# Startup load order, a separate semaphore for the weights, and the place of the second coefficient load in the first blend strip

A Trainium2 kernel in raw Bass, reviewed for correctness before it was run.

## The reference

~~~python
import numpy as np
import jax
import jax.numpy as jnp
def _softmax(x, axis=-1):
    return jax.nn.softmax(x, axis=axis)
def _gelu(x):
    return jax.nn.gelu(x, approximate=True)
def _silu(x):
    return jax.nn.silu(x)
def _sigmoid(x):
    return jax.nn.sigmoid(x)
def _layernorm(x, axis=-1, eps=1e-5):
    m = jnp.mean(x, axis=axis, keepdims=True)
    v = jnp.var(x, axis=axis, keepdims=True)
    return (x - m) / jnp.sqrt(v + eps)
def _scatter_add(tgt, idx, src, axis=0):
    return tgt.at[idx].add(src)
def _segment_sum(src, seg, n):
    return jax.ops.segment_sum(src, seg, n)
kernel_name = 'mk_conv_seq_d1_conv_nchw256_150d15'
def setup_inputs(seed: int = 0):
    np.random.seed(seed)
    _w = jnp.asarray
    def _rec_inputs():
        import jax
        import jax.numpy as jnp
        _gk = jax.random.key(seed)
        x = -7.109e-05 + 0.9999 * jax.random.normal(jax.random.fold_in(_gk, 1), (4, 256, 256, 256), jnp.float32)
        return x
    x = _rec_inputs()
    def _L0_conv_setup():
        import jax, jax.numpy as jnp
        from jax import lax
        import numpy as np
        K = 3
        def _hamming2d():
            return jnp.asarray(np.outer(np.hamming(K), np.hamming(K)), dtype=jnp.float32)
        key = jax.random.key(seed)
        k1, k2, k3 = jax.random.split(key, 3)
        B, C, H, W = (4, 256, 256, 256)
        comp = 64
        x = jax.random.normal(k1, (B, C, H, W), dtype=jnp.float32)
        w_comp = jax.random.normal(k2, (comp, C), dtype=jnp.float32) * np.sqrt(2.0 / (C + comp))
        w_gen = jax.random.normal(k3, (K * K, comp, 3, 3), dtype=jnp.float32) * 0.001
        b_gen = jnp.zeros((K * K,), dtype=jnp.float32)
        return {'x': x, 'w_comp': w_comp, 'w_gen': w_gen, 'b_gen': b_gen}
    _L0_conv_all = _L0_conv_setup()
    _L0_conv_in = {k: v for k, v in _L0_conv_all.items() if k in ('w_comp', 'w_gen', 'b_gen', )}
    del _L0_conv_all
    return {
        "x": x,
        "L0_conv_w_comp": _L0_conv_in["w_comp"],
        "L0_conv_w_gen": _L0_conv_in["w_gen"],
        "L0_conv_b_gen": _L0_conv_in["b_gen"],
    }
def reference(x, L0_conv_w_comp, L0_conv_w_gen, L0_conv_b_gen):
    import jax
    import jax.numpy as jnp
    def _L0_conv_ref(x, w_comp, w_gen, b_gen):
        import jax, jax.numpy as jnp
        from jax import lax
        import numpy as np
        K = 3
        def _hamming2d():
            return jnp.asarray(np.outer(np.hamming(K), np.hamming(K)), dtype=jnp.float32)
        B, C, H, W = x.shape
        KK = K * K
        compressed = jnp.einsum('bchw,oc->bohw', x, w_comp)
        logits = lax.conv_general_dilated(compressed, w_gen, window_strides=(1, 1), padding='SAME', dimension_numbers=('NCHW', 'OIHW', 'NCHW')) + b_gen[None, :, None, None]
        kw = jax.nn.softmax(logits, axis=1)
        kw = kw.reshape(B, H, W, K, K) * _hamming2d()
        kw = kw / (kw.sum(axis=(-1, -2), keepdims=True) + 1e-08)
        kw = jnp.transpose(kw, (0, 3, 4, 1, 2)).reshape(B, KK, H, W)
        pad = K // 2
        xp = jnp.pad(x, ((0, 0), (0, 0), (pad, pad), (pad, pad)), mode='reflect')
        agg = jnp.zeros_like(x)
        for i in range(K):
            for j in range(K):
                agg = agg + xp[:, :, i:i + H, j:j + W] * kw[:, i * K + j][:, None]
        highpass = x - agg
        return x + highpass
    def _gn(v, G=32, eps=1e-5):
        B_, C_, H_, W_ = v.shape
        g = v.reshape(B_, G, C_ // G, H_, W_)
        m = jnp.mean(g, axis=(2, 3, 4), keepdims=True)
        s = jnp.var(g, axis=(2, 3, 4), keepdims=True)
        return ((g - m) / jnp.sqrt(s + eps)).reshape(v.shape)
    def _ln_c(v, eps=1e-6):
        m = jnp.mean(v, axis=1, keepdims=True)
        s = jnp.var(v, axis=1, keepdims=True)
        return (v - m) / jnp.sqrt(s + eps)
    def _ln_t(v, eps=1e-5):
        m = jnp.mean(v, axis=-1, keepdims=True)
        s = jnp.var(v, axis=-1, keepdims=True)
        return (v - m) / jnp.sqrt(s + eps)
    def _to_tokens(v):
        B_, C_, H_, W_ = v.shape
        return v.reshape(B_, C_, H_ * W_).transpose(0, 2, 1)
    def _from_tokens(t, like):
        B_, C_, H_, W_ = like.shape
        return t.transpose(0, 2, 1).reshape(B_, C_, H_, W_)
    x = _L0_conv_ref(x, L0_conv_w_comp, L0_conv_w_gen, L0_conv_b_gen)
    return x
_drawn_inputs = setup_inputs
def setup_inputs(seed=0):
    import zlib
    import numpy as np
    out = dict(_drawn_inputs(seed))
    spreads = {'L0_conv_b_gen': (0.0, 0.8)}
    factors = {'L0_conv_w_comp': 8.0, 'L0_conv_w_gen': 8.0}
    for name, (base, spread) in spreads.items():
        noise = np.random.default_rng([zlib.crc32(name.encode()), seed]).standard_normal(out[name].shape)
        drawn = base * np.exp(spread * noise) if base else spread * noise
        out[name] = jnp.asarray(drawn.astype(out[name].dtype))
    for name, factor in factors.items():
        out[name] = (out[name] * factor).astype(out[name].dtype)
    return out
~~~

## The kernel before

This version passed the check below.

~~~python
import numpy as np
import concourse.bass as bass
import concourse.mybir as mybir
from concourse.alu_op_type import AluOpType as ALU
B, C, H, W = 4, 256, 256, 256
COMP = 64
K = 3
KK = K * K
P = 128
CH = C // P
WH = W // P
TILE_ROWS = 8
SLOTS = 4
UNIT_ROWS = TILE_ROWS * SLOTS
UNITS = H // UNIT_ROWS
TILES = H // TILE_ROWS
BLOCK_ROWS = 16
BLOCKS = H // BLOCK_ROWS
SLOTS_OF_SUMS = BLOCK_ROWS + 2
JK = K * KK
TAPS = K * JK
TAP_COLS = 512 - (BLOCK_ROWS - 1) * JK & ~1
CHUNK = 128
CHUNKS = (H // P) * (W // CHUNK)
SR, PC = 16, 12
TR = 9
IC = PC + 2
IPIX = TR * IC
TILED = 2
REACH = [0, SR - TR]
IR = TILED * TR
STRIPS = H // SR
PATCHES = -(-W // PC)
PAIRS = PATCHES // 2
PAIR_COLS = 2 * PC
LAST_COLS = W - (PAIRS - 1) * PAIR_COLS
KW_PITCH = PATCHES * PC
PARTS = 3
UNIT_COUNT = STRIPS * CH
PAIR_COUNT = UNIT_COUNT * PAIRS
BAND_COUNT = STRIPS * PAIRS
assert STRIPS * SR == H and IR == SR + 2 and IPIX <= P and CH == 2 and PAIRS % 2 == 1
assert TILED * TR * PAIR_COLS <= 512 and SLOTS_OF_SUMS * JK <= 512
NUMBERS = ["eps", "-2", "-1", "0", "2"]
def constants():
    ident = np.eye(P)
    from_left = np.eye(P, k=1)
    from_right = np.eye(P, k=-1)
    carry_left = np.zeros((P, P))
    carry_left[P - 1, 0] = 1
    carry_right = np.zeros((P, P))
    carry_right[0, P - 1] = 1
    spread = np.zeros((P, K, P))
    mask = np.zeros((P, TILED, TR, 2, PC))
    for r in range(TR):
        for s in range(IC):
            for phase in range(K):
                for part in range(PARTS):
                    spread[part * KK + (r - phase) % K * K + s % K, phase, r * IC + s] = 1
            for tile in range(TILED):
                for y in range(TR):
                    for z in range(PC):
                        i = tile * TR + r - REACH[tile] - y
                        mask[r * IC + s, tile, y, :, z] = 0 <= i < K and 0 <= s - z < K
    window = np.broadcast_to(np.outer(np.hamming(K), np.hamming(K)).reshape(-1), (P, KK))
    values = np.broadcast_to([1e-8 if n == "eps" else float(n) for n in NUMBERS], (P, len(NUMBERS)))
    return np.concatenate([ident, from_left, from_right, carry_left, carry_right,
                           spread.reshape(P, -1), mask.reshape(P, -1), window, values],
                          1).astype(np.float32)
def build(nc, ctx, x, w_comp, w_gen, b_gen, const, out, images=B):
    f32, bf16 = mybir.dt.float32, mybir.dt.bfloat16
    ACT = mybir.ActivationFunctionType
    AX = mybir.AxisListType
    def sb(name, shape, dt=f32):
        return ctx.enter_context(nc.sbuf_tensor(name, shape, dt))
    def sem(name):
        return ctx.enter_context(nc.semaphore(name))
    planes = nc.dram_tensor("planes", (images, KK, H, W), f32).ap()
    coefs = nc.dram_tensor("coefs", (images, PARTS * KK, H, W), bf16).ap()
    reread = planes.rearrange("n k h w -> n (k h w)").rearrange("n (h q) -> n h q", q=W * KK)
    x_rows = [sb(f"x_rows{c}", [P, CH * TILE_ROWS * W]) for c in range(CH)]
    patch_rows = [sb(f"patch_rows{c}", [P, PATCHES * IR * IC]) for c in range(CH)]
    tiles = [t[:, 0:CH * TILE_ROWS * W].rearrange("p (c h w) -> p c h w", c=CH, h=TILE_ROWS)
             for t in (*x_rows, *patch_rows)]
    halves = [t[:].rearrange("p (h w) -> p h w", h=SR) for t in x_rows]
    patches = [t[:].rearrange("p (q o) -> p q o", q=PATCHES) for t in patch_rows]
    first_row = sb("first_row", [P, CH, W])
    kw = sb("kw_strip", [P, SR, KW_PITCH], bf16)
    out_rows = [sb(f"out_rows{c}", [P, SR, W]) for c in range(CH)]
    const_sb = sb("const_sb", [P, const.shape[1]])
    spread_sb = sb("spread_sb", [P, K, P], bf16)
    comp_sb = sb("comp_sb", [COMP, C])
    gen_sb = sb("gen_sb", [COMP, TAPS])
    bias_sb = sb("bias_sb", [P, KK])
    taps_sb = sb("taps_sb", [P, CH, TAP_COLS])
    rowsum = sb("rowsum", [P, WH, UNIT_ROWS, JK])
    carry = [sb(f"carry{par}", [P, WH, JK]) for par in range(2)]
    logits = sb("logits", [P, WH * UNIT_ROWS, KK])
    top = sb("top", [P, WH * UNIT_ROWS])
    total = sb("total", [P, WH * UNIT_ROWS])
    scale = sb("scale", [P, WH * UNIT_ROWS])
    probs = sb("probs", [P, WH, KK, UNIT_ROWS])
    map_rows = sb("map_rows", [K * UNIT_ROWS, K, W])
    turned = [sb(f"turned{j}", [P, 2, TILED, P]) for j in range(2)]
    band = sb("band", [P, PAIRS, TILED, TR, PAIR_COLS])
    raw = sb("raw", [P, CHUNK, KK])
    weighed = sb("weighed", [P, KK, CHUNK])
    coef = sb("coef", [P, KK, CHUNK])
    pieces = sb("pieces", [P, PARTS * KK, CHUNK], bf16)
    norm = sb("norm", [P, 4, CHUNK])
    primer = sb("primer", [P, 32])
    at = 0
    def const_part(n):
        nonlocal at
        at += n
        return const_sb[:, at - n:at]
    ident, from_left, from_right, carry_left, carry_right = (const_part(P) for _ in range(5))
    spread32 = const_part(K * P)
    mask = const_part(TILED * TR * PAIR_COLS)
    window = const_part(KK).rearrange("p (i j) -> p i j", i=K)
    numbers = const_part(len(NUMBERS))
    banks = [ctx.enter_context(nc.psum_tensor(f"bank{n}", [P, 512], f32)) for n in range(8)]
    gather_ps = [[banks[2 * par + wh] for wh in range(WH)] for par in range(2)]
    logit_ps = banks[4:6]
    map_ps = banks[6:8]
    turn_ps = banks[0:2]
    spread_ps = banks[2:4]
    blend_ps = banks[4:6]
    const_in = sem("const_in")
    cleared = sem("cleared")
    spread_ready = sem("spread_ready")
    taps_made = sem("taps_made")
    taps_copied = sem("taps_copied")
    tile_in = [sem(f"tile_in{q}") for q in range(SLOTS)]
    scanned = sem("scanned")
    summed = sem("summed")
    lifted = sem("lifted")
    shifted = sem("shifted")
    logits_taken = sem("logits_taken")
    biased = sem("biased")
    topped = sem("topped")
    centered = sem("centered")
    powered = sem("powered")
    totalled = sem("totalled")
    inverted = sem("inverted")
    probs_made = sem("probs_made")
    flipped = sem("flipped")
    mapped = sem("mapped")
    planes_stored = sem("planes_stored")
    raw_in = sem("raw_in")
    refining = sem("refining")
    coefs_stored = sem("coefs_stored")
    first_in = sem("first_in")
    x_in = [sem(f"x_in{c}") for c in range(CH)]
    kw_in = sem("kw_in")
    haloed = sem("haloed")
    laid = sem("laid")
    crossed = sem("crossed")
    copied = sem("copied")
    spreaded = sem("spreaded")
    banded = sem("banded")
    blended = sem("blended")
    collected = sem("collected")
    collected_act = sem("collected_act")
    collected_last = sem("collected_last")
    stored = [sem(f"stored{c}") for c in range(CH)]
    def first_image(img):
        return isinstance(img, int) and img == 0
    def units(img, s, c=0):
        return (img + 1) * UNIT_COUNT + s * CH + c
    def pairs(img, s, c=0, m=0):
        return (img + 1) * PAIR_COUNT + s * (CH * PAIRS) + (c * PAIRS + m)
    def bands(img, s, m=0):
        return (img + 1) * BAND_COUNT + s * PAIRS + m
    def act_pairs(img, s, m=0):
        return (img + 1) * STRIPS * (PAIRS - 1) + s * (PAIRS - 1) + m
    def strips(img, s):
        return (img + 1) * STRIPS + s
    def ahead(eng, register, value):
        if isinstance(value, int):
            return value
        eng.reg_mov(register, value)
        return register
    block = ctx.enter_context(nc.Block())
    def schedule(eng, scan, blend):
        scan(0, "scan" if images > 1 else "blend")
        if images > 1:
            with eng.Fori(0, images - 2) as n:
                scan(n + 1, "blend")
                blend(n, "scan")
            scan(images - 1, "blend")
            blend(images - 2, "blend")
        blend(images - 1, None)
    def scans(img, nxt):
        return images if nxt is None else img + 2
    def to_finish(img, nxt):
        return None if nxt is None else img + 1
    @block.sync
    def _(sp):
        second_wait = sp.alloc_register("second_wait")
        def load_tile(img, it, q):
            src = x[bass.ds(img, 1)].rearrange("n (c p) h w -> p c (n h) w", c=CH)
            for c in range(CH):
                nc.sync.dma_start(tiles[q][:, c], src[:, c, bass.ds((it * SLOTS + q) * TILE_ROWS, TILE_ROWS), :])\
                    .then_inc(tile_in[q], 16)
        def enter_scan(img, q):
            if not first_image(img):
                if q < CH:
                    blend_through = ahead(sp, second_wait, units(img - 2, STRIPS - 1, q + 1))
                else:
                    blend_through = ahead(sp, second_wait, pairs(img - 2, STRIPS - 1, q + 1 - CH))
                sp.wait_ge(scanned, img * TILES - SLOTS + q + 1)
                sp.wait_ge(laid if q < CH else crossed, blend_through)
            load_tile(img, 0, q)
        def scan(img, nxt):
            with sp.Fori(1, UNITS) as it:
                for q in range(SLOTS):
                    sp.wait_ge(scanned, img * TILES + (it - 1) * SLOTS + q + 1)
                    load_tile(img, it, q)
            if nxt == "scan":
                for q in range(SLOTS):
                    enter_scan(img + 1, q)
            else:
                for c in range(CH):
                    sp.wait_ge(scanned, (img + 1) * TILES - SLOTS + c + 1)
                    enter_blend(img - 1 if images > 1 else img, c)
                first_kw(img - 1 if images > 1 else img)
        def load_half(img, s, c):
            src = x[bass.ds(img, 1)].rearrange("n (c p) h w -> p c (n h) w", c=CH)[:, c]
            rows = SR // 2
            for n in range(2):
                nc.sync.dma_start(halves[c][:, n * rows:(n + 1) * rows],
                                  src[:, bass.ds(s * SR + 1 + n * rows, rows), :]).then_inc(x_in[c], 16)
        def load_last_half(img, c):
            src = x[bass.ds(img, 1)].rearrange("n (c p) h w -> p c (n h) w", c=CH)[:, c]
            nc.sync.dma_start(halves[c][:, 0:SR - 1], src[:, H - SR + 1:H, :]).then_inc(x_in[c], 16)
            nc.sync.dma_start(halves[c][:, SR - 1], src[:, H - 2, :]).then_inc(x_in[c], 16)
        def load_kw(img, s):
            src = coefs[bass.ds(img, 1)].rearrange("n p h w -> p (n h) w")
            nc.sync.dma_start(kw[0:PARTS * KK, :, 0:W], src[:, bass.ds(s * SR, SR), :]).then_inc(kw_in, 16)
        def store(img, s, c):
            at = img * (C * H * W) + (s * (SR * W) + c * (P * H * W))
            dst = bass.AP(out.tensor, at, [[H * W, P], [1, SR * W]])
            if c == 0:
                sp.wait_ge(collected, bands(img, s + 1))
            else:
                last_done = ahead(sp, second_wait, strips(img, s + 1))
                sp.wait_ge(collected_act, act_pairs(img, s + 1))
                sp.wait_ge(collected_last, last_done)
            nc.sync.dma_start(dst, out_rows[c][:].rearrange("p y w -> p (y w)")).then_inc(stored[c], 16)
        def enter_blend(img, c):
            if c == 0:
                src = x[bass.ds(img, 1)].rearrange("n (c p) h w -> p c (n h) w", c=CH)
                nc.sync.dma_start(first_row[:], src[:, :, 0, :]).then_inc(first_in, 16)
            load_half(img, 0, c)
        def first_kw(img):
            sp.wait_ge(coefs_stored, 16 * CHUNKS * (img + 1))
            sp.wait_ge(cleared, 1)
            load_kw(img, 0)
        def load_next(img, s, load):
            for c in range(CH):
                sp.wait_ge(laid, units(img, s, c + 1))
                load(img, c)
        def strip(img, s):
            load_next(img, s, lambda img, c: load_half(img, s + 1, c))
            if isinstance(s, int):
                sp.wait_ge(spreaded, bands(img, 1))
                load_kw(img, 1)
            store(img, s, 0)
            sp.wait_ge(spreaded, bands(img, s + 2))
            load_kw(img, s + 2)
            store(img, s, 1)
        def blend(img, nxt):
            strip(img, 0)
            with sp.Fori(1, STRIPS - 2) as s:
                strip(img, s)
            s = STRIPS - 2
            load_next(img, s, load_last_half)
            store(img, s, 0)
            if nxt == "blend":
                sp.wait_ge(spreaded, bands(img, STRIPS))
                first_kw(img + 1)
            store(img, s, 1)
            s = STRIPS - 1
            if nxt == "scan":
                for q in range(SLOTS - 1):
                    enter_scan(img + 2, q)
            if nxt == "blend":
                load_next(img, s, lambda img, c: enter_blend(img + 1, c))
            store(img, s, 0)
            if nxt == "scan":
                enter_scan(img + 2, SLOTS - 1)
            store(img, s, 1)
        nc.sync.dma_start(const_sb[:], const).then_inc(const_in, 16)
        nc.sync.dma_start(comp_sb[:], w_comp).then_inc(const_in, 16)
        nc.sync.dma_start(gen_sb[:], w_gen).then_inc(const_in, 16)
        nc.sync.dma_start(bias_sb[:], b_gen[0:1, :].to_broadcast((P, KK))).then_inc(const_in, 16)
        for q in range(SLOTS):
            enter_scan(0, q)
        schedule(sp, scan, blend)
        for slot in range(2):
            sp.wait_ge(stored[slot], 16 * (1 + images * STRIPS))
    @block.tensor
    def _(pe):
        def scan_row(img, rr, it):
            q, row = divmod(rr, TILE_ROWS)
            par, yy = divmod(rr, BLOCK_ROWS)
            if row == 0:
                pe.wait_ge(tile_in[q], 32 * (img * UNITS + it + 1))
            if yy == 0 and not isinstance(it, int):
                pe.wait_ge(lifted, img * BLOCKS + 2 * it + par - 1)
            for wh in range(WH):
                for c in range(CH):
                    last = nc.tensor.matmul(
                        gather_ps[par][wh][:, yy * JK:yy * JK + TAP_COLS],
                        tiles[q][:, c, row, wh * P:(wh + 1) * P], taps_sb[:, c, :],
                        start=yy == 0 and c == 0, stop=yy == BLOCK_ROWS - 1 and c == CH - 1, skip_group_check=True)
            if row == TILE_ROWS - 1:
                last.then_inc(scanned, 1)
        def shift(img, u):
            if isinstance(u, int):
                pe.wait_ge(lifted, (img + 1) * BLOCKS)
            else:
                pe.wait_ge(summed, img * (UNITS - 1) + u + 1)
            pe.wait_ge(logits_taken, 2 * (img * UNITS + u) + 1)
            for wh in range(WH):
                o = logit_ps[wh][:, 0:UNIT_ROWS * KK]
                def tap(j, half):
                    return rowsum[:, half, :, j * KK:(j + 1) * KK]
                nc.tensor.matmul(o, from_left, tap(0, wh), start=True, stop=False)
                nc.tensor.matmul(o, from_right, tap(2, wh), start=False, stop=False)
                if wh == 0:
                    last = nc.tensor.matmul(o, carry_right, tap(2, 1), start=False, stop=True)
                else:
                    last = nc.tensor.matmul(o, carry_left, tap(0, 0), start=False, stop=True)
            last.then_inc(shifted, 1)
        def flip(img, u):
            pe.wait_ge(probs_made, img * UNITS + u + 1)
            pe.wait_ge(mapped, 2 * (img * UNITS + u) + 1)
            for g in range(K):
                for wh in range(WH):
                    o = map_ps[g // 2][0:K * UNIT_ROWS, (g % 2) * W + wh * P:(g % 2) * W + (wh + 1) * P]
                    last = nc.tensor.transpose(
                        o, probs[:, wh, g * K:(g + 1) * K, :].rearrange("p k h -> p (k h)"), ident)
            last.then_inc(flipped, 1)
        def unit(img, it):
            for rr in range(UNIT_ROWS):
                scan_row(img, rr, it)
                if isinstance(it, int):
                    if rr == TILE_ROWS and not first_image(img):
                        pe.wait_ge(collected, bands(img - 2, STRIPS))
                        pe.wait_ge(collected_last, strips(img - 2, STRIPS))
                else:
                    if rr == BLOCK_ROWS + 3:
                        shift(img, it - 1)
                    if rr == UNIT_ROWS - 1:
                        flip(img, it - 1)
        def scan(img, nxt):
            if not first_image(img):
                pe.wait_ge(copied, pairs(img - 2, STRIPS))
                pe.wait_ge(banded, bands(img - 2, STRIPS))
                pe.wait_ge(lifted, img * BLOCKS)
            unit(img, 0)
            with pe.Fori(1, UNITS) as it:
                unit(img, it)
            if nxt == "scan" or images == 1:
                shift(img, UNITS - 1)
                flip(img, UNITS - 1)
        def cross(img, s, c, m):
            pe.wait_ge(copied, pairs(img, s, c, m - 1))
            if m == 0:
                pe.wait_ge(laid, units(img, s, c + 1))
            for patch in range(2):
                for tile in range(TILED):
                    at = (patch * TILED + tile) * P
                    last = nc.tensor.transpose(
                        turn_ps[(c * PAIRS + m) % 2][0:IPIX, at:at + P],
                        patches[c][:, 2 * m + patch, tile * IPIX:(tile + 1) * IPIX], ident)
            last.then_inc(crossed, 1)
        def spread(img, s, m):
            pe.wait_ge(banded, bands(img, s, m - 1 if m else 0))
            o = spread_ps[m % 2][:, 0:TILED * TR * PAIR_COLS].rearrange(
                "p (t y z) -> p t y z", t=TILED, y=TR)
            for phase in range(K):
                first = [next(y for y in range(r, SR) if y % K == phase) for r in REACH]
                stride = (first[1] - REACH[1] - first[0]) + TR
                src = bass.AP(kw, first[0] * KW_PITCH + m * PAIR_COLS,
                              [[SR * KW_PITCH, P], [(first[1] - first[0]) * KW_PITCH, TILED],
                               [K * KW_PITCH, TR // K], [1, PAIR_COLS]])
                dst = o[:, :, first[0]::K, :]
                dst = bass.AP(dst.tensor, dst.offset, [dst.ap[0], [stride * PAIR_COLS, TILED],
                                                       [K * PAIR_COLS, TR // K], [1, PAIR_COLS]])
                last = nc.tensor.matmul(dst, spread_sb[:, phase, :], src,
                                        start=True, stop=True, skip_group_check=True)
            last.then_inc(spreaded, 1)
        def multiply(img, s, c, m):
            pe.wait_ge(copied, pairs(img, s, c, m + 1))
            if c == 0:
                pe.wait_ge(banded, bands(img, s, m + 1))
            if m >= 2:
                if c == 0:
                    pe.wait_ge(collected, bands(img, s, m - 1))
                else:
                    pe.wait_ge(collected_act, act_pairs(img, s, m - 1))
            elif c == 1:
                pe.wait_ge(collected, bands(img, s, PAIRS - 1 + m))
            elif m == 0:
                pe.wait_ge(collected_act, act_pairs(img, s))
            else:
                pe.wait_ge(collected_last, strips(img, s))
            n = c * PAIRS + m
            o = blend_ps[n % 2][:, 0:SR * PAIR_COLS].rearrange("p (y q z) -> p y q z", y=SR, q=2)
            for patch in range(2):
                for tile in range(TILED):
                    rows = slice(REACH[tile], REACH[tile] + TR)
                    last = nc.tensor.matmul(
                        o[:, rows, patch, :], turned[n % 2][0:IPIX, patch, tile, :],
                        band[0:IPIX, m, tile, :, patch * PC:(patch + 1) * PC],
                        start=tile == 0, stop=tile == TILED - 1, skip_group_check=True)
            last.then_inc(blended, 1)
        def strip(img, s, first, last, finish=None):
            for c in range(CH):
                for m in range(PAIRS):
                    if first and c == 0 and m + 2 < PAIRS:
                        spread(img, s, m + 2)
                    if m + 1 < PAIRS:
                        cross(img, s, c, m + 1)
                    elif c + 1 < CH:
                        cross(img, s, c + 1, 0)
                    elif not last:
                        cross(img, s + 1, 0, 0)
                    multiply(img, s, c, m)
                    if finish is not None and c == 0 and m == PAIRS // 2:
                        flip(finish, UNITS - 1)
                    if c == CH - 1 and not last:
                        if m == 0:
                            pe.wait_ge(kw_in, 16 * (img * STRIPS + s + 2))
                        spread(img, s + 1, m)
        def blend(img, nxt):
            finish = to_finish(img, nxt)
            if finish is not None:
                pe.wait_ge(lifted, scans(img, nxt) * BLOCKS - 1)
            cross(img, 0, 0, 0)
            if finish is not None:
                shift(finish, UNITS - 1)
            pe.wait_ge(spread_ready, 2)
            pe.wait_ge(kw_in, 16 * (img * STRIPS + 1))
            for m in range(2):
                spread(img, 0, m)
            pe.wait_ge(logits_taken, 2 * (scans(img, nxt) * UNITS) + 1)
            strip(img, 0, True, False, finish)
            with pe.Fori(1, STRIPS - 1) as s:
                strip(img, s, False, False)
            strip(img, STRIPS - 1, False, True)
        pe.wait_ge(const_in, 64)
        for c in range(CH):
            last = nc.tensor.matmul(banks[7][:, c * TAPS:(c + 1) * TAPS], comp_sb[:, c * P:(c + 1) * P],
                                    gen_sb[:], start=True, stop=True, skip_group_check=True)
        last.then_inc(taps_made, 1)
        pe.wait_ge(taps_copied, 1)
        pe.wait_ge(spread_ready, 1)
        schedule(pe, scan, blend)
    @block.scalar
    def _(act):
        def exponent(img, u):
            act.wait_ge(centered, img * UNITS + u + 1)
            nc.scalar.activation(logits[:], logits[:], ACT.Exp).then_inc(powered, 1)
        def map_out(img, u):
            n = img * UNITS + u
            act.wait_ge(flipped, n + 2)
            act.wait_ge(planes_stored, 48 * n + 16)
            nc.scalar.copy(map_rows[:, 0:2, :], map_ps[0][0:K * UNIT_ROWS, :].rearrange(
                "p (g w) -> p g w", g=2)).then_inc(mapped, 1)
            nc.scalar.copy(map_rows[:, 2, :], map_ps[1][0:K * UNIT_ROWS, 0:W]).then_inc(mapped, 1)
            act.wait_ge(mapped, 2 * n + 3)
            dst = planes[bass.ds(img, 1)].rearrange("n k h w -> (n k) h w")
            for g in range(K):
                act.dma_start(dst[g * K:(g + 1) * K, bass.ds(u * UNIT_ROWS, UNIT_ROWS), :],
                              map_rows[:, g, :]).then_inc(planes_stored, 16)
        def scan(img, nxt):
            with act.Fori(0, UNITS if nxt == "scan" or images == 1 else UNITS - 1) as u:
                exponent(img, u)
                map_out(img, u)
        def collect(img, s, m):
            act.wait_ge(blended, pairs(img, s, 1, m + 1))
            if m == 0:
                act.wait_ge(stored[1], 16 * (img * STRIPS + s + 1))
            nc.scalar.copy(out_rows[1][:, :, m * PAIR_COLS:(m + 1) * PAIR_COLS],
                           blend_ps[(PAIRS + m) % 2][:, 0:SR * PAIR_COLS].rearrange(
                               "p (y z) -> p y z", y=SR)).then_inc(collected_act, 1)
        def strip(img, s, finish=None):
            for c in range(CH):
                for m in range(PAIRS):
                    if finish is not None and c == 0:
                        if m == 2:
                            exponent(finish, UNITS - 1)
                        if m == PAIRS - 2:
                            map_out(finish, UNITS - 1)
                    n = c * PAIRS + m
                    act.wait_ge(crossed, pairs(img, s, c, m + 1))
                    act.wait_ge(blended, pairs(img, s, c, m - 1))
                    nc.scalar.copy(turned[n % 2][0:IPIX].rearrange("p a b c -> p (a b c)"),
                                   turn_ps[n % 2][0:IPIX, :]).then_inc(copied, 1)
                    if c == 1 and m:
                        collect(img, s, m - 1)
        def blend(img, nxt):
            strip(img, 0, to_finish(img, nxt))
            with act.Fori(1, STRIPS) as s:
                strip(img, s)
        schedule(act, scan, blend)
    @block.vector
    def _(dve):
        def take_logits(img, u):
            n = img * UNITS + u
            dve.wait_ge(shifted, n + 2)
            for wh in range(WH):
                nc.vector.tensor_tensor(
                    logits[:, wh * UNIT_ROWS:(wh + 1) * UNIT_ROWS, :],
                    logit_ps[wh][:, 0:UNIT_ROWS * KK].rearrange("p (y k) -> p y k", k=KK),
                    rowsum[:, wh, :, KK:2 * KK], ALU.add).then_inc(logits_taken, 1)
            dve.wait_ge(logits_taken, 2 * n + 3)
        def softmax(img, u, part):
            n = img * UNITS + u
            def per_pixel(a):
                return a[:].unsqueeze(2).to_broadcast((P, WH * UNIT_ROWS, KK))
            if part == 0:
                bias = bias_sb[:].unsqueeze(1).to_broadcast((P, WH * UNIT_ROWS, KK))
                nc.vector.tensor_tensor(logits[:], logits[:], bias, ALU.add).then_inc(biased, 1)
            if part == 1:
                dve.wait_ge(biased, n + 1)
                nc.vector.reduce_max(top[:], logits[:], AX.X).then_inc(topped, 1)
            if part == 2:
                dve.wait_ge(topped, n + 1)
                nc.vector.tensor_tensor(logits[:], logits[:], per_pixel(top), ALU.subtract).then_inc(centered, 1)
            if part == 3:
                dve.wait_ge(powered, n + 1)
                nc.vector.reduce_sum(total[:], logits[:], AX.X).then_inc(totalled, 1)
            if part == 4:
                dve.wait_ge(totalled, n + 1)
                nc.vector.reciprocal(scale[:], total[:]).then_inc(inverted, 1)
            if part == 5:
                dve.wait_ge(inverted, n + 1)
                dve.wait_ge(flipped, n + 1)
                for wh in range(WH):
                    rows = slice(wh * UNIT_ROWS, (wh + 1) * UNIT_ROWS)
                    last = nc.vector.tensor_tensor(
                        probs[:, wh].rearrange("p k y -> p y k"), logits[:, rows, :],
                        scale[:, rows].unsqueeze(2).to_broadcast((P, UNIT_ROWS, KK)), ALU.mult)
                last.then_inc(probs_made, 1)
        def close_row(img, b, par):
            dve.wait_ge(lifted, img * BLOCKS + b)
            row = (par + 1) % 2 * BLOCK_ROWS + BLOCK_ROWS - 1
            for wh in range(WH):
                sums = rowsum[:, wh, row, :]
                last = nc.vector.tensor_tensor(sums, gather_ps[par][wh][:, 0:JK], sums, ALU.add)
            return last
        def lift(par, first=False):
            for wh in range(WH):
                ps = gather_ps[par][wh]
                rows = rowsum[:, wh, par * BLOCK_ROWS:(par + 1) * BLOCK_ROWS, :].rearrange("p y t -> p (y t)")
                at = 0
                if not first:
                    nc.vector.tensor_tensor(rows[:, 0:JK], ps[:, JK:2 * JK], carry[1 - par][:, wh], ALU.add)
                    at = JK
                nc.vector.tensor_copy(rows[:, at:], ps[:, JK + at:(BLOCK_ROWS + 1) * JK])
                last = nc.vector.tensor_copy(carry[par][:, wh], ps[:, (BLOCK_ROWS + 1) * JK:SLOTS_OF_SUMS * JK])
            last.then_inc(lifted, 1)
        def scan(img, nxt):
            dve.wait_ge(scanned, img * TILES + 2)
            lift(0, True)
            dve.wait_ge(scanned, img * TILES + SLOTS)
            close_row(img, 1, 1)
            lift(1)
            def first_block(it):
                dve.wait_ge(scanned, img * TILES + it * SLOTS + 2)
                close_row(img, 2 * it, 0).then_inc(summed, 1)
                take_logits(img, it - 1)
                lift(0)
                for part in range(6):
                    softmax(img, it - 1, part)
            def second_block(it):
                dve.wait_ge(scanned, img * TILES + (it + 1) * SLOTS)
                close_row(img, 2 * it + 1, 1)
                lift(1)
            with dve.Fori(1, UNITS - 1) as it:
                first_block(it)
                second_block(it)
            first_block(UNITS - 1)
            if nxt == "blend":
                dve.wait_ge(scanned, (img + 1) * TILES - 1)
                for part in range(6):
                    lay_first(img - 1 if images > 1 else img, 0, part)
            second_block(UNITS - 1)
            take_logits(img, UNITS - 1)
            if nxt == "scan" or images == 1:
                for part in range(6):
                    softmax(img, UNITS - 1, part)
        def matrices(img, s, m):
            dve.wait_ge(spreaded, bands(img, s, m + 1))
            dve.wait_ge(blended, pairs(img, s - 1, 1, m + 1))
            nc.vector.tensor_tensor(
                band[0:IPIX, m].rearrange("p t y z -> p (t y z)"),
                spread_ps[m % 2][0:IPIX, 0:TILED * TR * PAIR_COLS], mask[0:IPIX], ALU.mult).then_inc(banded, 1)
        def collect(img, s, c, m, signal):
            dve.wait_ge(blended, pairs(img, s, c, m + 1))
            if m == 0:
                dve.wait_ge(stored[c], 16 * (img * STRIPS + s + 1))
            cols = PAIR_COLS if m < PAIRS - 1 else LAST_COLS
            nc.vector.tensor_copy(
                out_rows[c][:, :, m * PAIR_COLS:m * PAIR_COLS + cols],
                blend_ps[(c * PAIRS + m) % 2][:, 0:SR * PAIR_COLS].rearrange(
                    "p (y z) -> p y z", y=SR)[:, :, 0:cols]).then_inc(signal, 1)
        def lay_inner(src, c, to, n, pieces):
            rows = src.shape[1]
            inner = src[:, :, PC - 1:]
            count = (PATCHES - 2) // pieces
            nc.vector.tensor_copy(
                patches[c][:, 1 + n * count:1 + (n + 1) * count, to * IC:(to + rows) * IC].rearrange(
                    "p q (r s) -> p q r s", r=rows),
                bass.AP(inner.tensor, inner.offset + n * count * PC, [inner.ap[0], [PC, count], [W, rows], [1, IC]]))
        def lay_outer(src, c, to):
            rows = src.shape[1]
            dst = patches[c][:, :, to * IC:(to + rows) * IC].rearrange("p q (r s) -> p q r s", r=rows)
            right = (PATCHES - 1) * PC - 1
            nc.vector.tensor_copy(dst[:, 0, :, 1:IC], src[:, :, 0:IC - 1])
            nc.vector.tensor_copy(dst[:, PATCHES - 1, :, 0:W - right], src[:, :, right:W])
            for col, at, patch in ((1, 0, 0), (W - 2, W - right, PATCHES - 1)):
                last = nc.vector.tensor_copy(dst[:, patch, :, at], src[:, :, col])
            return last
        def lay_part(img, s, c, part):
            if part == 0:
                dve.wait_ge(crossed, pairs(img, s - 1, c + 1))
                nc.vector.tensor_copy(patches[c][:, :, 0:2 * IC],
                                      patches[c][:, :, SR * IC:IR * IC]).then_inc(haloed, 1)
            if part == 1:
                dve.wait_ge(haloed, img * ((STRIPS - 1) * CH) + (s - 1) * CH + c + 1)
                dve.wait_ge(x_in[c], 32 * (img * STRIPS + s + 1))
            if 0 < part < 5:
                lay_inner(halves[c], c, 2, part - 1, 4)
            if part == 5:
                lay_outer(halves[c], c, 2).then_inc(laid, 1)
        def lay_first(img, c, part):
            if part == 0:
                dve.wait_ge(first_in, 16 * (img + 1))
                dve.wait_ge(x_in[c], 32 * (img * STRIPS + 1))
                for src, to in ((halves[c][:, 0:1], 0), (first_row[:, c:c + 1], 1)):
                    lay_inner(src, c, to, 0, 1)
                    lay_outer(src, c, to)
            if 0 < part < 5:
                lay_inner(halves[c], c, 2, part - 1, 4)
            if part == 5:
                nc.vector.memset(patches[c][:, PATCHES - 1].rearrange("p (r s) -> p r s", s=IC)[
                    :, :, W - (PATCHES - 1) * PC + 2:], 0.0)
                lay_outer(halves[c], c, 2).then_inc(laid, 1)
        def first_strip(img, nxt):
            finish = to_finish(img, nxt)
            for m in range(2):
                if finish is not None:
                    softmax(finish, UNITS - 1, m)
                matrices(img, 0, m)
            for m in range(PAIRS):
                if finish is not None and m < 4:
                    softmax(finish, UNITS - 1, m + 2)
                if m + 2 < PAIRS:
                    matrices(img, 0, m + 2)
                collect(img, 0, 0, m, collected)
                if m == 3:
                    dve.wait_ge(scanned, scans(img, nxt) * TILES)
                    dve.wait_ge(crossed, pairs(img, 0))
                if m >= 3:
                    lay_first(img, 1, m - 3)
            for m in range(PAIRS):
                matrices(img, 1, m)
                lay_part(img, 1, 0, m)
            collect(img, 0, 1, PAIRS - 1, collected_last)
        def strip(img, s, nxt=None, last=False):
            for m in range(PAIRS):
                collect(img, s, 0, m, collected)
                lay_part(img, s, 1, m)
            for m in range(0 if last else PAIRS):
                matrices(img, s + 1, m)
                lay_part(img, s + 1, 0, m)
            if last and nxt == "blend":
                dve.wait_ge(crossed, pairs(img, s, 1))
                for part in range(6):
                    lay_first(img + 1, 0, part)
            collect(img, s, 1, PAIRS - 1, collected_last)
        def blend(img, nxt):
            first_strip(img, nxt)
            with dve.Fori(1, STRIPS - 1) as s:
                strip(img, s)
            strip(img, STRIPS - 1, nxt, True)
        nc.vector.memset(taps_sb[:, :, TAPS:], 0.0).then_inc(spread_ready, 1)
        dve.wait_ge(const_in, 64)
        nc.vector.tensor_copy(spread_sb[:].rearrange("p a b -> p (a b)"), spread32).then_inc(spread_ready, 1)
        dve.wait_ge(taps_made, 1)
        nc.vector.tensor_copy(taps_sb[:, :, 0:TAPS],
                              banks[7][:, 0:CH * TAPS].rearrange("p (c t) -> p c t", c=CH)).then_inc(taps_copied, 1)
        for at, (signal, n) in enumerate((
                (shifted, 1), (logits_taken, 1), (flipped, 1), (mapped, 1), (planes_stored, 16),
                (stored[0], 16), (stored[1], 16), (crossed, PAIR_COUNT), (copied, PAIR_COUNT),
                (blended, PAIR_COUNT), (spreaded, BAND_COUNT), (banded, BAND_COUNT), (collected, BAND_COUNT),
                (collected_act, STRIPS * (PAIRS - 1)), (collected_last, STRIPS), (laid, UNIT_COUNT))):
            nc.vector.memset(primer[:, at:at + 1], 0.0).then_inc(signal, n)
        schedule(dve, scan, blend)
    @block.gpsimd
    def _(pool):
        STEPS_A_CHUNK = 17
        def number(name, n=CHUNK):
            at = NUMBERS.index(name)
            return numbers[:, at:at + 1].to_broadcast((P, n))
        def chunk(img, ht, wc):
            n = img * CHUNKS + ht * (W // CHUNK) + wc
            count = n * STEPS_A_CHUNK
            done = 0
            def step(instruction):
                nonlocal done
                done += 1
                instruction.then_inc(refining, 1)
                pool.wait_ge(refining, count + done)
            w0 = wc * CHUNK
            nc.gpsimd.dma_start(raw[:].rearrange("p w k -> p (w k)"),
                                reread[bass.ds(img, 1)].rearrange("n h q -> (n h) q")[
                                    ht * P:(ht + 1) * P, w0 * KK:(w0 + CHUNK) * KK]).then_inc(raw_in, 16)
            pool.wait_ge(raw_in, 16 * (n + 1))
            for phase in range(K):
                first = (phase - w0) % K
                cols = slice(first, CHUNK, K)
                count_w = len(range(first, CHUNK, K))
                for j in range(K):
                    plane = (j + phase) % K
                    last = nc.gpsimd.tensor_tensor(
                        weighed[:, plane::K, cols],
                        raw[:, cols, j::K].rearrange("p w i -> p i w"),
                        window[:, :, j:j + 1].to_broadcast((P, K, count_w)), ALU.mult)
            step(last)
            sum4 = coef[:, 0:4]
            step(nc.gpsimd.tensor_tensor(sum4, weighed[:, 0:4], weighed[:, 4:8], ALU.add))
            sum2 = coef[:, 4:6]
            step(nc.gpsimd.tensor_tensor(sum2, sum4[:, 0:2], sum4[:, 2:4], ALU.add))
            step(nc.gpsimd.tensor_tensor(norm[:, 0], sum2[:, 0], sum2[:, 1], ALU.add))
            step(nc.gpsimd.tensor_tensor(norm[:, 1], norm[:, 0], weighed[:, 8], ALU.add))
            step(nc.gpsimd.tensor_tensor(norm[:, 0], norm[:, 1], number("eps"), ALU.add))
            step(nc.gpsimd.tensor_tensor(norm[:, 1], norm[:, 0], number("-1"), ALU.pow))
            step(nc.gpsimd.tensor_tensor(norm[:, 2], norm[:, 0], norm[:, 1], ALU.mult))
            step(nc.gpsimd.tensor_tensor(norm[:, 3], norm[:, 2], number("-2"), ALU.add))
            step(nc.gpsimd.tensor_tensor(norm[:, 0], norm[:, 1], norm[:, 3], ALU.mult))
            step(nc.gpsimd.tensor_tensor(coef[:], weighed[:], norm[:, 0:1].to_broadcast((P, KK, CHUNK)), ALU.mult))
            for phase in range(K):
                first = (phase - w0) % K
                centre = K + (1 + phase) % K
                mine = coef[:, centre, first::K]
                last = nc.gpsimd.tensor_tensor(mine, mine, number("2", mine.shape[1]), ALU.add)
            step(last)
            if ht or wc:
                pool.wait_ge(coefs_stored, 16 * n)
            high, mid, low = (pieces[:, part * KK:(part + 1) * KK] for part in range(PARTS))
            nothing = number("0").unsqueeze(1).to_broadcast((P, KK, CHUNK))
            step(nc.gpsimd.tensor_tensor(high, coef[:], nothing, ALU.add))
            step(nc.gpsimd.tensor_tensor(weighed[:], coef[:], high, ALU.subtract))
            step(nc.gpsimd.tensor_tensor(mid, weighed[:], nothing, ALU.add))
            step(nc.gpsimd.tensor_tensor(coef[:], weighed[:], mid, ALU.subtract))
            step(nc.gpsimd.tensor_tensor(low, coef[:], nothing, ALU.add))
            assert done == STEPS_A_CHUNK, done
            nc.gpsimd.dma_start(
                coefs[bass.ds(img, 1)].rearrange("n q h w -> h (n q) w")[ht * P:(ht + 1) * P, :, w0:w0 + CHUNK],
                pieces[:]).then_inc(coefs_stored, 16)
        nc.gpsimd.memset(kw[:], 0.0).then_inc(cleared, 1)
        pool.wait_ge(const_in, 64)
        with pool.Fori(0, images) as img:
            for ht in range(H // P):
                for wc in range(W // CHUNK):
                    if ht == 0 and wc == 0:
                        pool.wait_ge(planes_stored, 48 * UNITS * (img + 1) + 16)
                    chunk(img, ht, wc)
            pool.wait_ge(coefs_stored, 16 * CHUNKS * (img + 1))
_INS = ["x", "w_comp", "w_gen", "b_gen", "const"]
def program(nc, shapes):
    from contextlib import ExitStack
    f32 = mybir.dt.float32
    args = {n: nc.dram_tensor(n, shapes[n], f32, kind="ExternalInput").ap() for n in _INS}
    out = nc.dram_tensor("out", shapes["x"], f32, kind="ExternalOutput").ap()
    with ExitStack() as ctx:
        build(nc, ctx, *(args[n] for n in _INS), out, images=shapes["x"][0])
def kernel(x, L0_conv_w_comp, L0_conv_w_gen, L0_conv_b_gen):
    import concourse.bacc as bacc
    from concourse.bass_utils import run_bass_kernel_spmd
    gen = np.asarray(L0_conv_w_gen).transpose(1, 2, 3, 0)[:, ::-1].reshape(COMP, TAPS)
    arrays = {
        "x": np.ascontiguousarray(x),
        "w_comp": np.ascontiguousarray(L0_conv_w_comp),
        "w_gen": np.ascontiguousarray(gen),
        "b_gen": np.ascontiguousarray(L0_conv_b_gen).reshape(1, KK),
        "const": constants(),
    }
    nc = bacc.Bacc("TRN2", target_bir_lowering=False, num_devices=1)
    program(nc, {n: a.shape for n, a in arrays.items()})
    result = run_bass_kernel_spmd(nc, [arrays], core_ids=[0])
    return result.results[0]["out"]
~~~

## The change

The change shortens the head of the kernel. The two weight arrays get their own semaphore, so TensorE can form the taps and start scanning the first tile before the large constants array has landed. The wait for the constants moves to the places that first use them. In the first blend strip, the load of the next strip's coefficients is issued as soon as the current ones have been spread, instead of after both halves of `x` have been laid out.

~~~diff
--- before.py
+++ after.py
@@ -125,8 +125,9 @@
     map_ps = banks[6:8]
     turn_ps = banks[0:2]
     spread_ps = banks[2:4]
     blend_ps = banks[4:6]
+    weights_in = sem("weights_in")
     const_in = sem("const_in")
     cleared = sem("cleared")
     spread_ready = sem("spread_ready")
     taps_made = sem("taps_made")
@@ -261,12 +262,14 @@
             for c in range(CH):
                 sp.wait_ge(laid, units(img, s, c + 1))
                 load(img, c)
         def strip(img, s):
-            load_next(img, s, lambda img, c: load_half(img, s + 1, c))
-            if isinstance(s, int):
-                sp.wait_ge(spreaded, bands(img, 1))
-                load_kw(img, 1)
+            for c in range(CH):
+                sp.wait_ge(laid, units(img, s, c + 1))
+                load_half(img, s + 1, c)
+                if isinstance(s, int) and c == 0:
+                    sp.wait_ge(spreaded, bands(img, 1))
+                    load_kw(img, 1)
             store(img, s, 0)
             sp.wait_ge(spreaded, bands(img, s + 2))
             load_kw(img, s + 2)
             store(img, s, 1)
@@ -290,13 +293,14 @@
             store(img, s, 0)
             if nxt == "scan":
                 enter_scan(img + 2, SLOTS - 1)
             store(img, s, 1)
+        nc.sync.dma_start(comp_sb[:], w_comp).then_inc(weights_in, 16)
+        nc.sync.dma_start(gen_sb[:], w_gen).then_inc(weights_in, 16)
+        enter_scan(0, 0)
         nc.sync.dma_start(const_sb[:], const).then_inc(const_in, 16)
-        nc.sync.dma_start(comp_sb[:], w_comp).then_inc(const_in, 16)
-        nc.sync.dma_start(gen_sb[:], w_gen).then_inc(const_in, 16)
         nc.sync.dma_start(bias_sb[:], b_gen[0:1, :].to_broadcast((P, KK))).then_inc(const_in, 16)
-        for q in range(SLOTS):
+        for q in range(1, SLOTS):
             enter_scan(0, q)
         schedule(sp, scan, blend)
         for slot in range(2):
             sp.wait_ge(stored[slot], 16 * (1 + images * STRIPS))
@@ -317,8 +321,9 @@
                         start=yy == 0 and c == 0, stop=yy == BLOCK_ROWS - 1 and c == CH - 1, skip_group_check=True)
             if row == TILE_ROWS - 1:
                 last.then_inc(scanned, 1)
         def shift(img, u):
+            pe.wait_ge(const_in, 32)
             if isinstance(u, int):
                 pe.wait_ge(lifted, (img + 1) * BLOCKS)
             else:
                 pe.wait_ge(summed, img * (UNITS - 1) + u + 1)
@@ -451,9 +456,9 @@
             strip(img, 0, True, False, finish)
             with pe.Fori(1, STRIPS - 1) as s:
                 strip(img, s, False, False)
             strip(img, STRIPS - 1, False, True)
-        pe.wait_ge(const_in, 64)
+        pe.wait_ge(weights_in, 32)
         for c in range(CH):
             last = nc.tensor.matmul(banks[7][:, c * TAPS:(c + 1) * TAPS], comp_sb[:, c * P:(c + 1) * P],
                                     gen_sb[:], start=True, stop=True, skip_group_check=True)
         last.then_inc(taps_made, 1)
@@ -690,13 +695,13 @@
             with dve.Fori(1, STRIPS - 1) as s:
                 strip(img, s)
             strip(img, STRIPS - 1, nxt, True)
         nc.vector.memset(taps_sb[:, :, TAPS:], 0.0).then_inc(spread_ready, 1)
-        dve.wait_ge(const_in, 64)
-        nc.vector.tensor_copy(spread_sb[:].rearrange("p a b -> p (a b)"), spread32).then_inc(spread_ready, 1)
         dve.wait_ge(taps_made, 1)
         nc.vector.tensor_copy(taps_sb[:, :, 0:TAPS],
                               banks[7][:, 0:CH * TAPS].rearrange("p (c t) -> p c t", c=CH)).then_inc(taps_copied, 1)
+        dve.wait_ge(const_in, 32)
+        nc.vector.tensor_copy(spread_sb[:].rearrange("p a b -> p (a b)"), spread32).then_inc(spread_ready, 1)
         for at, (signal, n) in enumerate((
                 (shifted, 1), (logits_taken, 1), (flipped, 1), (mapped, 1), (planes_stored, 16),
                 (stored[0], 16), (stored[1], 16), (crossed, PAIR_COUNT), (copied, PAIR_COUNT),
                 (blended, PAIR_COUNT), (spreaded, BAND_COUNT), (banded, BAND_COUNT), (collected, BAND_COUNT),
@@ -765,9 +770,9 @@
             nc.gpsimd.dma_start(
                 coefs[bass.ds(img, 1)].rearrange("n q h w -> h (n q) w")[ht * P:(ht + 1) * P, :, w0:w0 + CHUNK],
                 pieces[:]).then_inc(coefs_stored, 16)
         nc.gpsimd.memset(kw[:], 0.0).then_inc(cleared, 1)
-        pool.wait_ge(const_in, 64)
+        pool.wait_ge(const_in, 32)
         with pool.Fori(0, images) as img:
             for ht in range(H // P):
                 for wc in range(W // CHUNK):
                     if ht == 0 and wc == 0:
~~~

## The check

The check is the build for the chip, then a run in the instruction-level simulator with its race detector on. The run must end, and the outputs must be finite and agree with the reference within bounds. The ways it can end:

A. it passes
B. a data race: two accesses to the same memory (SBUF, PSUM or DRAM) that nothing orders, a PSUM bank conflict among them
C. a semaphore race: a wait that different increments can meet, or an increment or clear that is not ordered with a wait and can change what the wait sees
D. deadlock or hang: instructions wait on each other for ever, whether the build finds the cycle, the simulator stops, or the run times out
E. NaN or inf turns up in an output or on the way
F. wrong values: finite, but they differ from the reference by more than the check allows
G. a read of memory that was never written or still holds another tile's data, or an access out of bounds
H. the build refuses the kernel: no space, an operand or instruction that the hardware rules do not allow, or a check of the builder such as low-precision accumulation
I. the chip stops the program with an error

## The review, before the run

**Constants read by TensorE.** This is the riskiest part, because PE no longer waits for `const_in` at its start.
- PE reads `const_sb` through `from_left`, `from_right` and the carries in `shift`, and through `ident` in `flip` and `cross`. Only `shift` has the new `pe.wait_ge(const_in, 32)`.
- In `scan(0, "scan")`, the loop `pe.Fori(1, UNITS)` runs for 1..7. Each trip calls `shift` at `rr == BLOCK_ROWS + 3` (row 19) and `flip` at row 31.
- The first `flip` therefore follows the first `shift` in PE order, and the first `cross` comes in a later `blend`. `unit(img, 0)` calls neither.
- `spread` reads `spread_sb` behind `pe.wait_ge(spread_ready, 2)`. Safe.

**Counts.**
- `weights_in` gets 16 + 16 from `comp_sb` and `gen_sb`. The only reader of those buffers is the taps matmul, after `wait_ge(weights_in, 32)`.
- `const_in` now gets 16 + 16 from `const_sb` and `bias_sb`. PE, DVE and Pool all wait for 32, and no wait for 64 is left.
- Both waits ask for the full sum, so neither can be met by a partial landing; the Trainium skill's "DMA: Bandwidth & Descriptors" says only the full count proves the data landed. Repeating the wait in a loop is harmless, since nothing clears `const_in`.

**DVE startup.**
- The order is now: memset of the taps padding, `taps_made`, taps copy, `const_in`, spread copy, primers.
- No cycle: `taps_made` needs only `weights_in`. The taps copy reads bank 7, not the constants.
- `mask` and `bias_sb` are first read in `matrices` and `softmax`, after the DVE wait.
- `spread_ready` reaches 1 by the memset and 2 by the copy, both on DVE in order. PE's wait for 1 covers the padding. The second increment may now come while PE is already scanning, but it cannot stand in for the first.

**Primers.**
- They still precede `schedule(dve, ...)`. PE can now scan before they run, but scanning raises only `scanned`, which is not primed.
- PE's first `shifted` increment needs `summed`, and `flipped` needs `probs_made`, both raised by DVE after the primers. Act's first `planes_stored` DMA follows `flipped >= 2`.
- The wait on `lifted` in unit 1 stops PE overwriting the gather banks if DVE is held by `const_in`.

**Tile loads.** `enter_scan(0, 0)` followed by `range(1, SLOTS)` issues each slot once. `tile_in[q]` still gets 32 per trip.

**Moved `load_kw(img, 1)`.** This is the place that deserves the least trust, because SP now waits on `spreaded` before it loads half 1 of strip 1.
- The wait is `bands(img, 1)`: all 11 spreads of strip 0 (22 patches, 11 pairs). The last spread is issued at `c == 0, m == 8`, needs `banded` through pair 9, and so needs DVE to reach `m == 7`.
- On the way DVE runs `lay_first(img, 1, 0)` at `m == 3`. That needs `x_in[1]` for strip 0, which `enter_blend(img, 1)` issued before the blend.
- `collect` at `m == 0` needs the previous image's store, already issued by SP. The finishing softmax, exponent and flip depend on PE, Act and DVE only.
- Nothing before that spread needs half 1 of strip 1; DVE first asks for it in `strip(img, 1)`.
- `laid` for `c == 1` comes at part 5 (`m == 8`), after `matrices(img, 0, 10)`, which itself waits for the eleventh spread. The new wait is thus met before the `laid` wait that follows it. No cycle.
- `kw` is overwritten only after every read of strip 0. `halves[c]` is still reloaded only after `laid` for that `c`. The `kw_in` and `x_in` totals are unchanged. In the loop `s` is not an int, so the order there is as before.

**Build, values.** There is one more semaphore, 44 in all. SBUF, PSUM, shapes and dtypes are untouched, no arithmetic changes, and no new uninitialised read appears.

Chances: A 94%, B 2%, C 1%, D 1%, E 0.3%, F 0.5%, G 0.6%, H 0.5%, I 0.1%.

Forecast: A.

## The result

The version passed the check.

## Which parts matter

Each of these was run through the same check:

- the change without its part at lines 265 to 268 (from `load_next(img, s, lambda img, c: load_half(img, s + 1, c))`) of the kernel before: passed the check
- the change without its part at lines 294 to 321 (from `nc.sync.dma_start(const_sb[:], const).then_inc(const_in, 16)`) of the kernel before: failed with a semaphore race ("SemaphoreRace: Pool (I-8099) waits for semaphore $101 const_in >= 32, which can be met by SP (I-52) (incremented it to 16), SP (I-53) (incremented it to 32) and also by SP (I-54) (incremented it to 48), SP (I-55) (incremented it to 64): on hardware the wait may pass after either.")
- the change without its part at lines 699 to 769 (from `for at, (signal, n) in enumerate((`) of the kernel before: deadlocked ("DeadlockException: Deadlock detected! / simulate(): machine quiescent with 5 timeline(s) still parked — deadlock: /   core 0 I-299: parked on SemWait { wait: SyncWait { sync_type: semaphore, id: 127, ant_name: Some("coefs_stored"), wait_mode: sem_ge_reg, wait_value: None, wait_reg: Some("SP_tmp_296") }, receive_overhead_ns: 0 }")

## Why

The change regroups semaphores and reorders loads at startup, moves two waits and moves one load in the first blend strip. It holds because each count still equals the full sum of its increments, and because each early start is fenced where it first needs the missing data.

**`const_in` and `weights_in`.**
- After the change SP raises `const_in` by 16 for `const_sb` and by 16 for `bias_sb`, and `weights_in` by 16 each for `comp_sb` and `gen_sb`. Every wait asks for 32, the full sum.
- That equality is what makes the wait mean "both have landed". The Trainium skill's page "DMA: Bandwidth & Descriptors" says that increments of DMAs in flight on one semaphore can fill each other's counts.
- The run without lines 294 to 321 shows the slip. All four DMAs went back to `const_in` while Pool still waited for 32, and the check answered "can be met by SP (I-52) (incremented it to 16), SP (I-53) (incremented it to 32) and also by SP (I-54) (incremented it to 48), SP (I-55) (incremented it to 64)".
- That variant also never raises `weights_in`, so PE could not have passed its first wait. The semaphore race is what was reported.

**The waiters changed with the counts.**
- The run without lines 699 to 769 kept `pool.wait_ge(const_in, 64)`, left out DVE's wait and its copy into `spread_sb`, and deadlocked.
- In code order, Pool's wait stands before its image loop, and inside that loop come the DMAs that raise `coefs_stored`. SP's `first_kw` waits on `coefs_stored` at the end of a scan that leads into a blend.
- `const_in` stops at 32, so Pool never enters the loop and SP waits for Pool. The message shows SP parked on `coefs_stored`.
- In the same variant `spread_ready` stops at 1, so PE's `pe.wait_ge(spread_ready, 2)` could not be met either. The printed text does not show where PE was parked.

**PE without its early wait for the constants.**
- The first constants PE reads are in `shift`, which opens with `pe.wait_ge(const_in, 32)`. `flip` and `cross` come later in PE order.
- A second chain covers the first `shift`. It waits on `summed`, which DVE raises only inside `scan`, and DVE's own `const_in` wait stands before `schedule(dve, scan, blend)`. By the code the wait in `shift` looks redundant; leaving out that line alone was not run.
- Moving DVE's wait below the primers, or dropping it alone, was not run.

**The taps.** DVE now copies the taps before it waits for the constants. This closes no cycle: `taps_made` needs only `weights_in`, and PE's `spread_ready >= 1` comes from the padding memset.

**The moved `load_kw(img, 1)`.**
- `sp.wait_ge(spreaded, bands(img, 1))` still stands in front of it, so all 11 spreads of strip 0 have read `kw` before it is overwritten.
- SP cannot hang there. The eleventh spread needs nothing that SP loads later in the strip.
- DVE raises `laid` for `c == 1` at `m == 8`, after `matrices(img, 0, 10)` has itself waited for that spread. The new wait is therefore always met before the `laid` wait that follows it.
- Leaving this part out also passed, so correctness does not depend on it. A load issued before the `spreaded` wait could overwrite `kw` under PE's reads; not run.

The evidence does not show how much time any of the three moves saves. The two failing runs each remove several lines together, so they show that the counts must change as a set and do not isolate single lines.

## On a chip

The pass does not tell whether the earlier taps or the earlier coefficient load shorten the run on a chip; no timing is shown. That a wait for the full 32 proves both DMAs landed on hardware rests on the Trainium skill's "DMA: Bandwidth & Descriptors"; no chip run is shown.

## The review in hindsight

The forecast was right. The deciding step was the count: "Both waits ask for the full sum, so neither can be met by a partial landing", with the check that "no wait for 64 is left". The two failing runs agree with these points: 32 against four DMAs was a semaphore race, and a remaining 64, in a variant that also lost the copy into `spread_sb`, was a deadlock.

The argument for the moved `load_kw` also holds, but one number in it is wrong. The review says the last spread "needs `banded` through pair 9, and so needs DVE to reach `m == 7`". `spread(img, s, 10)` waits for `bands(img, s, m - 1)`, which is nine increments, so pairs 0 to 8. Pair 8 is made by `matrices(img, 0, m + 2)` at `m == 6`. The conclusion does not change, since neither step needs half 1 of strip 1.

The review ranked the constants read by PE as the riskiest part and rested the reads of `const_sb` on the wait in `shift`. Under the primers it noted that the first `shifted` increment needs `summed`, but not that `summed`, raised only after DVE's own `const_in` wait, already orders the first `shift` behind the constants.

## What to carry to other kernels

When DMAs are moved from one semaphore to another, recount the sum on both and find every waiter on every engine. A wait below the sum was refused here as a semaphore race, and a wait above it deadlocked. When a start-of-kernel wait is moved to its first use, list all readers of that data and name for each the wait or chain that now orders it. When a load is moved earlier, keep its wait for the last reader of the buffer, and check that this reader needs nothing the waiting engine issues afterwards.
